# Double-buffered bf16 parts with semaphores per half, and a tail that takes all its row sums through the tensor engine

A Trainium2 kernel in raw Bass, reviewed for correctness before it was run.

## The reference

~~~python
import numpy as np
import jax
import jax.numpy as jnp
def _softmax(x, axis=-1):
    return jax.nn.softmax(x, axis=axis)
def _gelu(x):
    return jax.nn.gelu(x, approximate=True)
def _silu(x):
    return jax.nn.silu(x)
def _sigmoid(x):
    return jax.nn.sigmoid(x)
def _layernorm(x, axis=-1, eps=1e-05):
    m = jnp.mean(x, axis=axis, keepdims=True)
    v = jnp.var(x, axis=axis, keepdims=True)
    return (x - m) / jnp.sqrt(v + eps)
def _scatter_add(tgt, idx, src, axis=0):
    return tgt.at[idx].add(src)
def _segment_sum(src, seg, n):
    return jax.ops.segment_sum(src, seg, n)
kernel_name = 'mk_rec_standalone_d1_rec_r8_9c35a6'
def setup_inputs(seed: int=0):
    np.random.seed(seed)
    _w = jnp.asarray
    def _rec_inputs():
        import jax
        import jax.numpy as jnp
        _rk = jax.random.key(seed)
        r_goods = -6.35064e-05 + 0.99983 * jax.random.normal(jax.random.fold_in(_rk, 1), (2048, 200, 32), jnp.float32)
        r_candidate_ad = -0.00499425 + 1.0058 * jax.random.normal(jax.random.fold_in(_rk, 2), (2048, 32), jnp.float32)
        return (r_goods, r_candidate_ad)
    r_goods, r_candidate_ad = _rec_inputs()
    def _L0_rec_setup():
        import jax, jax.numpy as jnp
        import numpy as np
        B, N, K = (1024, 200, 32)
        HID = 36
        IN_DIM = K * (K + 2)
        key = jax.random.key(seed)
        ks = jax.random.split(key, 4)
        candidate_ad = jax.random.normal(ks[0], (B, K), dtype=jnp.float32)
        goods = jax.random.normal(ks[1], (B, N, K), dtype=jnp.float32)
        W1 = jax.random.normal(ks[2], (IN_DIM, HID), dtype=jnp.float32) * (1.0 / np.sqrt(IN_DIM))
        b1 = jnp.zeros((HID,), dtype=jnp.float32)
        W2 = jax.random.normal(ks[3], (HID, 1), dtype=jnp.float32) * (1.0 / np.sqrt(HID))
        b2 = jnp.zeros((1,), dtype=jnp.float32)
        return {'candidate_ad': candidate_ad, 'goods': goods, 'W1': W1, 'b1': b1, 'W2': W2, 'b2': b2}
    _L0_rec_all = _L0_rec_setup()
    _L0_rec_in = {k: v for k, v in _L0_rec_all.items() if k in ('W1', 'b1', 'W2', 'b2')}
    del _L0_rec_all
    return {'r_goods': r_goods, 'r_candidate_ad': r_candidate_ad, 'L0_rec_W1': _L0_rec_in['W1'], 'L0_rec_b1': _L0_rec_in['b1'], 'L0_rec_W2': _L0_rec_in['W2'], 'L0_rec_b2': _L0_rec_in['b2']}
def reference(r_goods, r_candidate_ad, L0_rec_W1, L0_rec_b1, L0_rec_W2, L0_rec_b2):
    import jax
    import jax.numpy as jnp
    def _L0_rec_ref(candidate_ad, goods, W1, b1, W2, b2):
        import jax, jax.numpy as jnp
        import numpy as np
        B, N, K = (1024, 200, 32)
        HID = 36
        IN_DIM = K * (K + 2)
        Bs, Ns, Ks = goods.shape
        outer = jnp.einsum('bi,bnj->bnij', candidate_ad, goods).reshape(Bs, Ns, Ks * Ks)
        k_b = jnp.broadcast_to(candidate_ad[:, None, :], (Bs, Ns, Ks))
        h1 = jnp.concatenate((k_b, goods, outer), axis=-1)
        act = jax.nn.sigmoid(h1 @ W1 + b1)
        weight = act @ W2 + b2
        out = jnp.sum(goods * weight, axis=1)
        return out
    y = _L0_rec_ref(r_candidate_ad, r_goods, L0_rec_W1, L0_rec_b1, L0_rec_W2, L0_rec_b2)
    return y
_drawn_inputs = setup_inputs
def setup_inputs(seed=0):
    import zlib
    import numpy as np
    out = dict(_drawn_inputs(seed))
    spreads = {'L0_rec_b1': (0.0, 0.352)}
    factors = {}
    for name, (base, spread) in spreads.items():
        noise = np.random.default_rng([zlib.crc32(name.encode()), seed]).standard_normal(out[name].shape)
        drawn = base * np.exp(spread * noise) if base else spread * noise
        out[name] = jnp.asarray(drawn.astype(out[name].dtype))
    for name, factor in factors.items():
        out[name] = (out[name] * factor).astype(out[name].dtype)
    return out
~~~

## The kernel before

This version passed the check below.

~~~python
from contextlib import ExitStack
import concourse.bass as bass
from concourse import mybir
F32 = mybir.dt.float32
BF16 = mybir.dt.bfloat16
ALU = mybir.AluOpType
ACT = mybir.ActivationFunctionType
P = 128
B, N, K, H = 2048, 200, 32, 36
Q = 4
HALF_H = H // 2
ROWS = 3 * H + HALF_H
DUO_B = 7
U = 4
DUOS = 294
UNITS = 2 * DUOS
TILES = UNITS // U
BLOCK = 4
COL_TILES = 4
DUOS_C = BLOCK * U // 2 // COL_TILES
SLOTS = 16
TURNS = TILES // SLOTS
REST = TILES - TURNS * SLOTS
TURN_BLOCKS = SLOTS // BLOCK
BLOCKS = TURNS * TURN_BLOCKS
ACT_SLOTS = 8
BD_SLOTS = 4
SUM_LAG = 2
LAG = 10
PARTS = 3
CUT_AT = BLOCK + 2
MOVE_AT = 12
WIDE = 1
WIDE_SLOTS = 2 * BLOCK
WIDEN_AT = (0, 1, 2, 3)
LOAD = 1
STORE = 8
W1_CHUNKS = 6
BANK = 512
C_QMASK = 0
C_B1 = C_QMASK + Q
C_B2 = C_B1 + 2
C_W1B = C_B2 + 1
C_W1A = C_W1B + H
C_W2 = C_W1A + 2 * P
C_ALL = C_W2 + DUOS_C * 2 * 32
def build(nc, goods_t, cand_t, w1_outer, small, spread, out_t):
    with ExitStack() as ctx:
        def sb(name, shape, dt=F32):
            return ctx.enter_context(nc.sbuf_tensor(name, shape, dt))
        def ps(name, shape):
            return ctx.enter_context(nc.psum_tensor(name, shape, F32))
        def sem(name):
            return ctx.enter_context(nc.semaphore(name))
        goods = sb("goods", [P, SLOTS, U, N])
        act = sb("act", [P, ACT_SLOTS, U, N])
        wb = sb("wb", [P, H, DUOS, 2])
        bd = sb("bd", [P, BD_SLOTS, U, ROWS])
        consts = sb("consts", [P, C_ALL])
        spread_sb = sb("spread_sb", [PARTS * 32, DUOS_C * 2, P], BF16)
        bias = sb("bias", [P, DUOS, 2])
        wsum = sb("wsum", [P, 2, N])
        wide = sb("wide", [P, WIDE_SLOTS, WIDE, N])
        left = sb("left", [P, N])
        parts = sb("parts", [P, PARTS, N], BF16)
        stack = sb("stack", [PARTS * 32, 2, COL_TILES, N], BF16)
        out_stage = sb("out_stage", [P, SLOTS * U])
        act_flat = act[:, :, :, :].rearrange("p t u n -> p (t u n)")
        w1_bd = act_flat[:, 0:H * P].rearrange("p (h c) -> p h c", h=H)
        cand = act_flat[:, H * P:H * P + UNITS].rearrange("p (a d) -> p a d", a=2)
        qmask = consts[:, C_QMASK:C_QMASK + Q]
        b1 = consts[:, C_B1:C_B1 + 2]
        b2 = consts[:, C_B2:C_B2 + 1]
        w1_goods = consts[:, C_W1B:C_W1B + H]
        w1_cand = consts[:, C_W1A:C_W1A + 2 * P].rearrange("p (a c) -> p a c", a=2)
        w2 = consts[:, C_W2:C_ALL].rearrange("p (v c) -> p v c", c=32)
        bias_flat = bias[:, :, :].rearrange("p d a -> p (d a)")
        z_ps = [[ps(f"z_ps{a}{b}", [P, BANK]) for b in range(2)] for a in range(2)]
        w_ps = [ps(f"w_ps{a}", [P, BANK]) for a in range(2)]
        spread_ps = [ps(f"spread_ps{a}", [P, BANK]) for a in range(2)]
        wb_ps = [z_ps[0][0], z_ps[0][1], z_ps[1][0], z_ps[1][1]]
        consts_loaded = sem("consts_loaded")
        cand_loaded = sem("cand_loaded")
        spread_loaded = sem("spread_loaded")
        w1_loaded = [sem(f"w1_loaded{i}") for i in range(W1_CHUNKS)]
        goods_loaded = [sem(f"goods_loaded{i}") for i in range(SLOTS // LOAD)]
        stack_loaded = [sem(f"stack_loaded{m}") for m in range(COL_TILES)]
        wide_loaded = [sem(f"wide_loaded{i}") for i in range(WIDE_SLOTS)]
        out_stored = [sem(f"out_stored{i}") for i in range(SLOTS // STORE)]
        wb_made = sem("wb_made")
        wb_kept = [sem("wb_kept0"), sem("wb_kept1")]
        bias_made = sem("bias_made")
        bias_kept = sem("bias_kept")
        bd_ready = sem("bd_ready")
        z_done = sem("z_done")
        act_done = sem("act_done")
        w_made = sem("w_made")
        w_kept = sem("w_kept")
        part_step = sem("part_step")
        spread_done = sem("spread_done")
        pooled = sem("pooled")
        block = ctx.enter_context(nc.Block())
        def turns(eng, step):
            for u in range(SLOTS):
                step(0, u)
            with eng.Fori(1, TURNS) as turn:
                for u in range(SLOTS):
                    step(turn, u)
        def reached(turn, u, least):
            return not isinstance(turn, int) or SLOTS * turn + u >= least
        @block.sync
        def _(sp):
            sp.dma_start(cand, cand_t[:, :, :]).then_inc(cand_loaded, 16)
            step_h = H // W1_CHUNKS
            for c in range(W1_CHUNKS):
                sp.dma_start(w1_bd[:, c * step_h:(c + 1) * step_h, :],
                             w1_outer[:, c * step_h:(c + 1) * step_h, :]).then_inc(w1_loaded[c], 16)
            def move(k, half):
                sp.wait_ge(part_step, 3 * k + 3)
                for m in range(COL_TILES):
                    sp.dma_start(stack[:, half, m, :], parts[32 * m:32 * m + 32, :, :]).then_inc(stack_loaded[m], 16)
            def widen(half, v):
                for w in range(WIDE):
                    row = 32 * (v % 2 * 2 + w) + DUO_B * (v // 2)
                    sp.dma_start(wide[:, BLOCK * half + v, w, :],
                                 wsum[row:row + Q, half, :].unsqueeze(1).broadcast_to([Q, K, N])
                                 ).then_inc(wide_loaded[BLOCK * half + v], 16)
            def moves(turn, u):
                first = (u - MOVE_AT) // BLOCK * BLOCK
                if reached(turn, u, MOVE_AT):
                    if u - MOVE_AT == first:
                        move(TURN_BLOCKS * turn + first // BLOCK, (first // BLOCK) % 2)
                    for v in range(BLOCK):
                        if WIDEN_AT[v] == (u - MOVE_AT - first) and (turn is not TURNS or first + v < REST):
                            widen((first // BLOCK) % 2, v)
            def store(turn, offset, tiles):
                tile = SLOTS * turn + offset
                sp.wait_ge(pooled, 2 * (tile + tiles))
                sp.dma_start(out_t[:, bass.ds(U * tile, U * tiles)],
                             out_stage[:, U * offset:U * (offset + tiles)]).then_inc(out_stored[offset // STORE], 16)
            def step(turn, u):
                moves(turn, u)
                if u % STORE == STORE - 1 and reached(turn, u, SLOTS):
                    store(turn - 1, u + 1 - STORE, STORE)
                if u % LOAD == 0:
                    load(turn, u, LOAD)
            def load(turn, u, tiles):
                tile = SLOTS * turn + u
                if reached(turn, u, SLOTS):
                    sp.wait_ge(pooled, 2 * (tile - SLOTS + tiles))
                sp.dma_start(goods[:, u:u + tiles, :, :].rearrange("p t s n -> p (t s n)"),
                             goods_t[:, bass.ds(tile, tiles), :].rearrange("p t n -> p (t n)")
                             ).then_inc(goods_loaded[u // LOAD], 16)
            turns(sp, step)
            for u in range(MOVE_AT + REST):
                if u < REST and u % LOAD == 0:
                    load(TURNS, u, min(LOAD, REST - u))
                moves(TURNS, u)
            store(TURNS - 1, 0, STORE)
            store(TURNS - 1, STORE, STORE)
            store(TURNS, 0, REST)
            sp.wait_ge(out_stored[0], 16 * (TURNS + 1))
            sp.wait_ge(out_stored[1], 16 * TURNS)
        @block.gpsimd
        def _(pool):
            pool.wait_ge(consts_loaded, 16)
            pool.wait_ge(wb_kept[0], H)
            pool.wait_ge(wb_kept[1], H)
            def step(turn, u):
                slot = u % BD_SLOTS
                tile = SLOTS * turn + u
                if reached(turn, u, BD_SLOTS):
                    pool.wait_ge(z_done, 2 * (tile - BD_SLOTS) + 2)
                src = wb[:, :, bass.ds(U // 2 * tile, U // 2), :].rearrange("p h d a -> p (d a) h")
                nc.gpsimd.tensor_tensor(
                    bd[:, slot, :, 0:3 * H].rearrange("p u (q h) -> p u q h", q=3),
                    src.unsqueeze(2).broadcast_to([P, U, 3, H]),
                    qmask[:, 0:3].unsqueeze(1).unsqueeze(3).broadcast_to([P, U, 3, H]), ALU.mult).then_inc(bd_ready, 1)
                for a in range(2):
                    src = wb[:, HALF_H * a:HALF_H * (a + 1), bass.ds(U // 2 * tile, U // 2), a]
                    nc.gpsimd.tensor_tensor(
                        bd[:, slot, a::2, 3 * H:ROWS], src.rearrange("p h d -> p d h"),
                        qmask[:, 3:4].unsqueeze(1).broadcast_to([P, U // 2, HALF_H]), ALU.mult).then_inc(bd_ready, 1)
            turns(pool, step)
            for u in range(REST):
                step(TURNS, u)
        @block.tensor
        def _(pe):
            pe.wait_ge(cand_loaded, 16)
            for h in range(H):
                if h % (H // W1_CHUNKS) == 0:
                    pe.wait_ge(w1_loaded[h // (H // W1_CHUNKS)], 16)
                for a in range(2):
                    if h >= 2:
                        pe.wait_ge(wb_kept[a], h - 1)
                    nc.tensor.matmul(wb_ps[2 * (h % 2) + a][:, 0:DUOS], w1_bd[:, h, :], cand[:, a, :],
                                     start=True, stop=True).then_inc(wb_made, 1)
            pe.wait_ge(consts_loaded, 16)
            for a in range(2):
                nc.tensor.matmul(spread_ps[a][:, 0:DUOS], w1_cand[:, a, :], cand[:, a, :],
                                 start=True, stop=True).then_inc(bias_made, 1)
            pe.wait_ge(spread_loaded, 16)
            pe.wait_ge(bias_kept, 2)
            def row_sums(turn, v, a, tiles=2):
                tile = SLOTS * turn + v
                k = TURN_BLOCKS * turn + v // BLOCK
                if a == 0:
                    pe.wait_ge(act_done, 2 * (tile + tiles))
                    if v % BLOCK == 0 and (not isinstance(k, int) or k >= 2):
                        pe.wait_ge(w_kept, 2 * (k - 1))
                d = v % BLOCK // 2
                short = isinstance(tile, int) and tile + 2 > TILES
                for m in range(U // 2 * tiles):
                    last = nc.tensor.matmul(w_ps[v // BLOCK % 2][32 * m:32 * m + 32, 0:N], w2[0:ROWS, 2 * d + a, :],
                                            act[0:ROWS, (v + m // 2) % ACT_SLOTS, m % 2 * 2 + a, :],
                                            start=(d == 0 and a == 0),
                                            stop=(a == 1 and (d == DUOS_C - 1 or isinstance(tile, int)
                                                              and tile + 2 * tiles > TILES)),
                                            skip_group_check=True)
                last.then_inc(w_made, 1)
            def spread_half(turn, v, half):
                k = TURN_BLOCKS * turn + v // BLOCK
                tile = SLOTS * turn + v
                m, d = v % 2 * 2 + half, v % BLOCK // 2
                if v % BLOCK < 2:
                    pe.wait_ge(stack_loaded[m], 16 * (k + 1))
                if not isinstance(tile, int) or tile >= 1:
                    pe.wait_ge(pooled, 2 * (tile - 1) + half + 1)
                for a in range(1 if half < WIDE else 0, 2):
                    last = nc.tensor.matmul(spread_ps[half][:, N * a:N * a + N], spread_sb[:, 2 * d + a, :],
                                            stack[:, (v // BLOCK) % 2, m, :], start=True, stop=True)
                last.then_inc(spread_done, 1)
            def products(turn, u, half):
                tile = SLOTS * turn + u
                if half == 0:
                    if u % LOAD == 0:
                        pe.wait_ge(goods_loaded[u // LOAD], 16 * (turn + 1))
                    pe.wait_ge(bd_ready, 3 * tile + 3)
                if reached(turn, u, 2):
                    pe.wait_ge(act_done, 2 * (tile - 2) + half + 1)
                for a in range(2):
                    last = nc.tensor.matmul(z_ps[u % 2][half][0:ROWS, N * a:N * a + N],
                                            bd[:, u % BD_SLOTS, 2 * half + a, :], goods[:, u, 2 * half + a, :],
                                            start=True, stop=True)
                last.then_inc(z_done, 1)
            def step(turn, u):
                for half in range(2):
                    if reached(turn, u, LAG):
                        spread_half(turn, u - LAG, half)
                    products(turn, u, half)
                if reached(turn, u, SUM_LAG):
                    row_sums(turn, u - 2 - u % 2, u % 2)
            turns(pe, step)
            for u in range(REST):
                step(TURNS, u)
            row_sums(TURNS, 0, 1)
            for a in range(2):
                row_sums(TURNS, 2, a, tiles=1)
            for u in range(REST, LAG + REST):
                for half in range(2):
                    spread_half(TURNS, u - LAG, half)
        @block.scalar
        def _(sc):
            sc.dma_start(consts[:, :], small[:, :]).then_inc(consts_loaded, 16)
            sc.dma_start(spread_sb[:, :, :], spread[:, :, :]).then_inc(spread_loaded, 16)
            sc.wait_ge(consts_loaded, 16)
            for h in range(H):
                sc.wait_ge(wb_made, 2 * h + 2)
                nc.scalar.activation(wb[:, h, :, 1], wb_ps[2 * (h % 2) + 1][:, 0:DUOS], ACT.Identity,
                                     bias=w1_goods[:, h:h + 1]).then_inc(wb_kept[1], 1)
            sc.wait_ge(bias_kept, 2)
            def keep(k, bank, made=BLOCK):
                sc.wait_ge(w_made, BLOCK * k + made)
                if not isinstance(k, int) or k >= 1:
                    for m in range(COL_TILES):
                        sc.wait_ge(stack_loaded[m], 16 * k)
                nc.scalar.activation(wsum[:, bank, :], w_ps[bank][:, 0:N], ACT.Identity, bias=b2).then_inc(w_kept, 1)
                nc.scalar.activation(parts[:, 0, :], w_ps[bank][:, 0:N], ACT.Identity, bias=b2).then_inc(w_kept, 1)
            def step(turn, u):
                tile = SLOTS * turn + u
                if u % 4 == 0 and reached(turn, u, ACT_SLOTS):
                    sc.wait_ge(w_made, tile + 4 - ACT_SLOTS)
                for half in range(2):
                    sc.wait_ge(z_done, 2 * tile + half + 1)
                    for a in range(2):
                        last = nc.scalar.activation(act[0:ROWS, u % ACT_SLOTS, 2 * half + a, :],
                                                    z_ps[u % 2][half][0:ROWS, N * a:N * a + N], ACT.Sigmoid,
                                                    bias=bias_flat[0:ROWS, bass.ds(U * tile + 2 * half + a, 1)])
                    last.then_inc(act_done, 1)
                first = u + 1 - CUT_AT
                if first % BLOCK == 0 and reached(turn, u, CUT_AT - 1):
                    keep(TURN_BLOCKS * turn + first // BLOCK, first // BLOCK % 2)
            turns(sc, step)
            for u in range(REST):
                step(TURNS, u)
            keep(BLOCKS, 0, REST + 1)
        @block.vector
        def _(dve):
            dve.wait_ge(consts_loaded, 16)
            for h in range(H):
                dve.wait_ge(wb_made, 2 * h + 1)
                nc.vector.tensor_scalar(wb[:, h, :, 0], wb_ps[2 * (h % 2)][:, 0:DUOS], w1_goods[:, h:h + 1], None,
                                        ALU.add).then_inc(wb_kept[0], 1)
            for a in range(2):
                dve.wait_ge(bias_made, a + 1)
                nc.vector.tensor_scalar(bias[:, :, a], spread_ps[a][:, 0:DUOS], b1[:, a:a + 1], None,
                                        ALU.add).then_inc(bias_kept, 1)
            def cut(k, half):
                dve.wait_ge(w_kept, 2 * k + 2)
                nc.vector.tensor_tensor(left[:, :], wsum[:, half, :], parts[:, 0, :], ALU.subtract).then_inc(part_step, 1)
                dve.wait_ge(part_step, 3 * k + 1)
                nc.vector.tensor_copy(parts[:, 1, :], left[:, :]).then_inc(part_step, 1)
                dve.wait_ge(part_step, 3 * k + 2)
                nc.vector.tensor_tensor(parts[:, 2, :], left[:, :], parts[:, 1, :],
                                        ALU.subtract).then_inc(part_step, 1)
            def visits(turn, v):
                return SLOTS // WIDE_SLOTS * turn + v // WIDE_SLOTS
            def pool_tile(turn, v):
                tile = SLOTS * turn + v
                if v % STORE == 0 and (not isinstance(tile, int) or tile >= SLOTS):
                    dve.wait_ge(out_stored[v // STORE % 2], 16 * (turn + v // SLOTS))
                for half in range(2):
                    if half == 0:
                        dve.wait_ge(wide_loaded[v % WIDE_SLOTS], 16 * (WIDE * (visits(turn, v)) + WIDE))
                    dve.wait_ge(spread_done, 2 * tile + half + 1)
                    for a in range(2):
                        unit = 2 * half + a
                        column = v % SLOTS * U + unit
                        if half < WIDE and a == 0:
                            sums = wide[:, v % WIDE_SLOTS, half, :]
                        else:
                            sums = spread_ps[half][:, N * a:N * a + N]
                        last = nc.vector.tensor_tensor_reduce(
                            goods[:, v % SLOTS, unit, :], sums, goods[:, v % SLOTS, unit, :],
                            1.0, 0.0, ALU.mult, ALU.add, out_stage[:, column:column + 1])
                    last.then_inc(pooled, 1)
            def step(turn, u):
                if reached(turn, u, LAG):
                    pool_tile(turn, u - LAG)
                first = u - CUT_AT
                if first % BLOCK == 0 and reached(turn, u, CUT_AT):
                    cut(TURN_BLOCKS * turn + first // BLOCK, first // BLOCK % 2)
            turns(dve, step)
            for u in range(LAG + REST):
                pool_tile(TURNS, u - LAG)
                if u == CUT_AT - BLOCK:
                    cut(BLOCKS - 1, 1)
                if u == CUT_AT - 1:
                    cut(BLOCKS, 0)
def kernel(r_goods, r_candidate_ad, L0_rec_W1, L0_rec_b1, L0_rec_W2, L0_rec_b2):
    import numpy as np
    import concourse.bacc as bacc
    from concourse.bass_utils import run_bass_kernel_spmd
    f32 = np.float32
    w1 = np.asarray(L0_rec_W1)
    b1 = np.asarray(L0_rec_b1)
    w2 = np.asarray(L0_rec_W2)[:, 0]
    w1_cand, w1_goods, w1_out = w1[:K], w1[K:2 * K], w1[2 * K:].reshape(K, K, H)
    batch_of = np.array([[DUO_B * d + (q if a == 0 else 4 + q if q < 3 else 3) for q in range(Q)]
                         for d in range(DUOS) for a in range(2)])
    goods = np.zeros((DUO_B * DUOS, N, K), f32)
    goods[:B] = np.asarray(r_goods)
    cands = np.zeros((DUO_B * DUOS, K), f32)
    cands[:B] = np.asarray(r_candidate_ad)
    goods_t = np.ascontiguousarray(goods[batch_of].transpose(1, 3, 0, 2)).reshape(P, TILES, U * N)
    cand_t = np.ascontiguousarray(
        cands[batch_of].reshape(DUOS, 2, Q, K).transpose(2, 3, 1, 0)).reshape(P, 2, DUOS)
    w1_outer = np.zeros((Q, K, H, Q, K), f32)
    w1a = np.zeros((Q, K, 2, P), f32)
    b1c = np.zeros((P, 2), f32)
    w2c = np.zeros((P, DUOS_C, 2, 32), f32)
    qmask = np.zeros((Q, K, Q), f32)
    spread = np.zeros((32, PARTS, DUOS_C, 2, Q, K), mybir.dt.np(BF16))
    for q in range(Q):
        w1_outer[q, :, :, q, :] = w1_out.transpose(0, 2, 1)
        qmask[q, :, q] = 1.0
        for a in range(2):
            hs = slice(0, H) if q < 3 else slice(HALF_H * a, HALF_H * (a + 1))
            rows = slice(H * q, H * q + H) if q < 3 else slice(3 * H, ROWS)
            w1a[q, :, a, rows] = w1_cand[:, hs]
            b1c[rows, a] = b1[hs]
            for d in range(DUOS_C):
                batch = DUO_B * d + batch_of[a, q]
                w2c[rows, d, a, batch] = w2[hs]
                spread[batch, :, d, a, q, :] = 1.0
    small = np.zeros((P, C_ALL), f32)
    small[:, C_QMASK:C_B1] = qmask.reshape(P, Q)
    small[:, C_B1:C_B2] = b1c
    small[:, C_B2] = np.asarray(L0_rec_b2)[0]
    small[:, C_W1B:C_W1A] = np.tile(w1_goods, (Q, 1))
    small[:, C_W1A:C_W2] = w1a.reshape(P, 2 * P)
    small[:, C_W2:C_ALL] = w2c.reshape(P, DUOS_C * 2 * 32)
    nc = bacc.Bacc("TRN2", target_bir_lowering=False, num_devices=1)
    arrays, args = {}, []
    for name, a in (("goods_t", goods_t), ("cand_t", cand_t), ("w1_outer", w1_outer.reshape(P, H, P)),
                    ("small", small), ("spread", spread.reshape(PARTS * 32, DUOS_C * 2, P))):
        arrays[name] = a
        args.append(nc.dram_tensor(name, a.shape, mybir.dt.from_np(a.dtype), kind="ExternalInput").ap())
    out_t = nc.dram_tensor("out_t", (P, UNITS), F32, kind="ExternalOutput").ap()
    build(nc, *args, out_t)
    r = run_bass_kernel_spmd(nc, [arrays], core_ids=[0])
    got = np.asarray(r.results[0]["out_t"]).reshape(Q, K, DUOS, 2).transpose(2, 3, 0, 1)
    batches = np.concatenate((got[:, 0], got[:, 1, 0:3]), axis=1)
    return np.ascontiguousarray(batches.reshape(DUO_B * DUOS, K)[:B])
~~~

## The change

The change loosens the coupling between successive blocks of four tiles. `parts` gets two halves and `stack_loaded` one semaphore set per half, so `keep` for a block waits only for the move two blocks earlier instead of the previous one. For the last tiles, `by_dma` returns 0, so they skip the broadcast DMA into `wide` and use a spread matmul for all four units. The final `cut` is also issued one tile earlier, which shortens the drain of the pipeline.

~~~diff
--- before.py
+++ after.py
@@ -31,9 +31,8 @@
 CUT_AT = BLOCK + 2
 MOVE_AT = 12
 WIDE = 1
 WIDE_SLOTS = 2 * BLOCK
-WIDEN_AT = (0, 1, 2, 3)
 LOAD = 1
 STORE = 8
 W1_CHUNKS = 6
 BANK = 512
@@ -61,9 +60,9 @@
         bias = sb("bias", [P, DUOS, 2])
         wsum = sb("wsum", [P, 2, N])
         wide = sb("wide", [P, WIDE_SLOTS, WIDE, N])
         left = sb("left", [P, N])
-        parts = sb("parts", [P, PARTS, N], BF16)
+        parts = sb("parts", [P, 2, PARTS, N], BF16)
         stack = sb("stack", [PARTS * 32, 2, COL_TILES, N], BF16)
         out_stage = sb("out_stage", [P, SLOTS * U])
         act_flat = act[:, :, :, :].rearrange("p t u n -> p (t u n)")
         w1_bd = act_flat[:, 0:H * P].rearrange("p (h c) -> p h c", h=H)
@@ -83,9 +82,9 @@
         cand_loaded = sem("cand_loaded")
         spread_loaded = sem("spread_loaded")
         w1_loaded = [sem(f"w1_loaded{i}") for i in range(W1_CHUNKS)]
         goods_loaded = [sem(f"goods_loaded{i}") for i in range(SLOTS // LOAD)]
-        stack_loaded = [sem(f"stack_loaded{m}") for m in range(COL_TILES)]
+        stack_loaded = [[sem(f"stack_loaded{i}{m}") for m in range(COL_TILES)] for i in range(2)]
         wide_loaded = [sem(f"wide_loaded{i}") for i in range(WIDE_SLOTS)]
         out_stored = [sem(f"out_stored{i}") for i in range(SLOTS // STORE)]
         wb_made = sem("wb_made")
         wb_kept = [sem("wb_kept0"), sem("wb_kept1")]
@@ -107,33 +106,36 @@
                 for u in range(SLOTS):
                     step(turn, u)
         def reached(turn, u, least):
             return not isinstance(turn, int) or SLOTS * turn + u >= least
+        def moved(turn, b):
+            return 16 * (TURN_BLOCKS // 2 * turn + b // 2 + 1)
+        def by_dma(turn, v):
+            return 0 if isinstance(turn, int) and SLOTS * turn + v >= SLOTS * TURNS - BLOCK else WIDE
         @block.sync
         def _(sp):
             sp.dma_start(cand, cand_t[:, :, :]).then_inc(cand_loaded, 16)
             step_h = H // W1_CHUNKS
             for c in range(W1_CHUNKS):
                 sp.dma_start(w1_bd[:, c * step_h:(c + 1) * step_h, :],
                              w1_outer[:, c * step_h:(c + 1) * step_h, :]).then_inc(w1_loaded[c], 16)
-            def move(k, half):
-                sp.wait_ge(part_step, 3 * k + 3)
+            def move(turn, b):
+                sp.wait_ge(part_step, 3 * (TURN_BLOCKS * turn + b) + 3)
                 for m in range(COL_TILES):
-                    sp.dma_start(stack[:, half, m, :], parts[32 * m:32 * m + 32, :, :]).then_inc(stack_loaded[m], 16)
-            def widen(half, v):
-                for w in range(WIDE):
+                    sp.dma_start(stack[:, b % 2, m, :],
+                                 parts[32 * m:32 * m + 32, b % 2, :, :]).then_inc(stack_loaded[b % 2][m], 16)
+            def widen(half, v, units):
+                for w in range(units):
                     row = 32 * (v % 2 * 2 + w) + DUO_B * (v // 2)
                     sp.dma_start(wide[:, BLOCK * half + v, w, :],
                                  wsum[row:row + Q, half, :].unsqueeze(1).broadcast_to([Q, K, N])
                                  ).then_inc(wide_loaded[BLOCK * half + v], 16)
             def moves(turn, u):
-                first = (u - MOVE_AT) // BLOCK * BLOCK
                 if reached(turn, u, MOVE_AT):
-                    if u - MOVE_AT == first:
-                        move(TURN_BLOCKS * turn + first // BLOCK, (first // BLOCK) % 2)
-                    for v in range(BLOCK):
-                        if WIDEN_AT[v] == (u - MOVE_AT - first) and (turn is not TURNS or first + v < REST):
-                            widen((first // BLOCK) % 2, v)
+                    b, v = (u - MOVE_AT) // BLOCK, (u - MOVE_AT) % BLOCK
+                    if v == 0:
+                        move(turn, b)
+                    widen(b % 2, v, by_dma(turn, BLOCK * b + v))
             def store(turn, offset, tiles):
                 tile = SLOTS * turn + offset
                 sp.wait_ge(pooled, 2 * (tile + tiles))
                 sp.dma_start(out_t[:, bass.ds(U * tile, U * tiles)],
@@ -151,9 +153,9 @@
                 sp.dma_start(goods[:, u:u + tiles, :, :].rearrange("p t s n -> p (t s n)"),
                              goods_t[:, bass.ds(tile, tiles), :].rearrange("p t n -> p (t n)")
                              ).then_inc(goods_loaded[u // LOAD], 16)
             turns(sp, step)
-            for u in range(MOVE_AT + REST):
+            for u in range(MOVE_AT + 1):
                 if u < REST and u % LOAD == 0:
                     load(TURNS, u, min(LOAD, REST - u))
                 moves(TURNS, u)
             store(TURNS - 1, 0, STORE)
@@ -218,16 +220,15 @@
                                                               and tile + 2 * tiles > TILES)),
                                             skip_group_check=True)
                 last.then_inc(w_made, 1)
             def spread_half(turn, v, half):
-                k = TURN_BLOCKS * turn + v // BLOCK
                 tile = SLOTS * turn + v
                 m, d = v % 2 * 2 + half, v % BLOCK // 2
                 if v % BLOCK < 2:
-                    pe.wait_ge(stack_loaded[m], 16 * (k + 1))
+                    pe.wait_ge(stack_loaded[v // BLOCK % 2][m], moved(turn, v // BLOCK))
                 if not isinstance(tile, int) or tile >= 1:
                     pe.wait_ge(pooled, 2 * (tile - 1) + half + 1)
-                for a in range(1 if half < WIDE else 0, 2):
+                for a in range(1 if half < by_dma(turn, v) else 0, 2):
                     last = nc.tensor.matmul(spread_ps[half][:, N * a:N * a + N], spread_sb[:, 2 * d + a, :],
                                             stack[:, (v // BLOCK) % 2, m, :], start=True, stop=True)
                 last.then_inc(spread_done, 1)
             def products(turn, u, half):
@@ -268,15 +269,15 @@
                 sc.wait_ge(wb_made, 2 * h + 2)
                 nc.scalar.activation(wb[:, h, :, 1], wb_ps[2 * (h % 2) + 1][:, 0:DUOS], ACT.Identity,
                                      bias=w1_goods[:, h:h + 1]).then_inc(wb_kept[1], 1)
             sc.wait_ge(bias_kept, 2)
-            def keep(k, bank, made=BLOCK):
-                sc.wait_ge(w_made, BLOCK * k + made)
-                if not isinstance(k, int) or k >= 1:
+            def keep(turn, b, made=BLOCK):
+                sc.wait_ge(w_made, BLOCK * (TURN_BLOCKS * turn + b) + made)
+                if not isinstance(turn, int) or TURN_BLOCKS * turn + b >= 2:
                     for m in range(COL_TILES):
-                        sc.wait_ge(stack_loaded[m], 16 * k)
-                nc.scalar.activation(wsum[:, bank, :], w_ps[bank][:, 0:N], ACT.Identity, bias=b2).then_inc(w_kept, 1)
-                nc.scalar.activation(parts[:, 0, :], w_ps[bank][:, 0:N], ACT.Identity, bias=b2).then_inc(w_kept, 1)
+                        sc.wait_ge(stack_loaded[b % 2][m], moved(turn, b - 2))
+                for kept in (wsum[:, b % 2, :], parts[:, b % 2, 0, :]):
+                    nc.scalar.activation(kept, w_ps[b % 2][:, 0:N], ACT.Identity, bias=b2).then_inc(w_kept, 1)
             def step(turn, u):
                 tile = SLOTS * turn + u
                 if u % 4 == 0 and reached(turn, u, ACT_SLOTS):
                     sc.wait_ge(w_made, tile + 4 - ACT_SLOTS)
@@ -288,13 +289,13 @@
                                                     bias=bias_flat[0:ROWS, bass.ds(U * tile + 2 * half + a, 1)])
                     last.then_inc(act_done, 1)
                 first = u + 1 - CUT_AT
                 if first % BLOCK == 0 and reached(turn, u, CUT_AT - 1):
-                    keep(TURN_BLOCKS * turn + first // BLOCK, first // BLOCK % 2)
+                    keep(turn, first // BLOCK)
             turns(sc, step)
             for u in range(REST):
                 step(TURNS, u)
-            keep(BLOCKS, 0, REST + 1)
+            keep(TURNS, 0, REST + 1)
         @block.vector
         def _(dve):
             dve.wait_ge(consts_loaded, 16)
             for h in range(H):
@@ -304,30 +305,31 @@
             for a in range(2):
                 dve.wait_ge(bias_made, a + 1)
                 nc.vector.tensor_scalar(bias[:, :, a], spread_ps[a][:, 0:DUOS], b1[:, a:a + 1], None,
                                         ALU.add).then_inc(bias_kept, 1)
-            def cut(k, half):
+            def cut(turn, b):
+                k, half = TURN_BLOCKS * turn + b, b % 2
                 dve.wait_ge(w_kept, 2 * k + 2)
-                nc.vector.tensor_tensor(left[:, :], wsum[:, half, :], parts[:, 0, :], ALU.subtract).then_inc(part_step, 1)
+                nc.vector.tensor_tensor(left[:, :], wsum[:, half, :], parts[:, half, 0, :], ALU.subtract).then_inc(part_step, 1)
                 dve.wait_ge(part_step, 3 * k + 1)
-                nc.vector.tensor_copy(parts[:, 1, :], left[:, :]).then_inc(part_step, 1)
+                nc.vector.tensor_copy(parts[:, half, 1, :], left[:, :]).then_inc(part_step, 1)
                 dve.wait_ge(part_step, 3 * k + 2)
-                nc.vector.tensor_tensor(parts[:, 2, :], left[:, :], parts[:, 1, :],
+                nc.vector.tensor_tensor(parts[:, half, 2, :], left[:, :], parts[:, half, 1, :],
                                         ALU.subtract).then_inc(part_step, 1)
             def visits(turn, v):
                 return SLOTS // WIDE_SLOTS * turn + v // WIDE_SLOTS
             def pool_tile(turn, v):
                 tile = SLOTS * turn + v
                 if v % STORE == 0 and (not isinstance(tile, int) or tile >= SLOTS):
                     dve.wait_ge(out_stored[v // STORE % 2], 16 * (turn + v // SLOTS))
                 for half in range(2):
-                    if half == 0:
-                        dve.wait_ge(wide_loaded[v % WIDE_SLOTS], 16 * (WIDE * (visits(turn, v)) + WIDE))
+                    if half < by_dma(turn, v):
+                        dve.wait_ge(wide_loaded[v % WIDE_SLOTS], 16 * (WIDE * visits(turn, v) + half + 1))
                     dve.wait_ge(spread_done, 2 * tile + half + 1)
                     for a in range(2):
                         unit = 2 * half + a
                         column = v % SLOTS * U + unit
-                        if half < WIDE and a == 0:
+                        if half < by_dma(turn, v) and a == 0:
                             sums = wide[:, v % WIDE_SLOTS, half, :]
                         else:
                             sums = spread_ps[half][:, N * a:N * a + N]
                         last = nc.vector.tensor_tensor_reduce(
@@ -338,16 +340,16 @@
                 if reached(turn, u, LAG):
                     pool_tile(turn, u - LAG)
                 first = u - CUT_AT
                 if first % BLOCK == 0 and reached(turn, u, CUT_AT):
-                    cut(TURN_BLOCKS * turn + first // BLOCK, first // BLOCK % 2)
+                    cut(turn, first // BLOCK)
             turns(dve, step)
             for u in range(LAG + REST):
                 pool_tile(TURNS, u - LAG)
                 if u == CUT_AT - BLOCK:
-                    cut(BLOCKS - 1, 1)
-                if u == CUT_AT - 1:
-                    cut(BLOCKS, 0)
+                    cut(TURNS, -1)
+                if u == REST + 1:
+                    cut(TURNS, 0)
 def kernel(r_goods, r_candidate_ad, L0_rec_W1, L0_rec_b1, L0_rec_W2, L0_rec_b2):
     import numpy as np
     import concourse.bacc as bacc
     from concourse.bass_utils import run_bass_kernel_spmd
~~~

## The check

The check is the build for the chip, then a run in the instruction-level simulator with its race detector on. The run must end, and the outputs must be finite and agree with the reference within bounds. The ways it can end:

A. it passes
B. a data race: two accesses to the same memory (SBUF, PSUM or DRAM) that nothing orders, a PSUM bank conflict among them
C. a semaphore race: a wait that different increments can meet, or an increment or clear that is not ordered with a wait and can change what the wait sees
D. deadlock or hang: instructions wait on each other for ever, whether the build finds the cycle, the simulator stops, or the run times out
E. NaN or inf turns up in an output or on the way
F. wrong values: finite, but they differ from the reference by more than the check allows
G. a read of memory that was never written or still holds another tile's data, or an access out of bounds
H. the build refuses the kernel: no space, an operand or instruction that the hardware rules do not allow, or a check of the builder such as low-precision accumulation
I. the chip stops the program with an error

## The review, before the run

**Counts.** `moved(turn, b)` is 16·(k//2+1) for block k = 4·turn+b, which matches one DMA per parity semaphore every second block. `keep` uses `b - 2`, and block 2 is the first to wait, for 16. A second move on a semaphore cannot be in flight: move k needs cut k, which needs keep k, which waited for move k−2. Safe.

**`by_dma`.** It returns 0 only for an int turn and tile ≥ 140. The Fori steps reach tile 133, so SP, PE and DVE agree on every tile. SP's shortened `range(MOVE_AT + 1)` ends at move 36, and no widen is lost. `wide_loaded` waits 16·(tile//8+1), as before.

**`parts`.** `keep` k rewrites half k%2 after move k−2 has completed. Cut k follows keep k. Safe.

**`left`.** In the loop, cut k comes after `pool_tile(4k-4)`, which needs move k−1 and so all of cut k−1. In the tail, cut 36 comes after `pool_tile` of tile 138, whose spread waits on `pooled` for the first half of tile 137, which DVE issues after all of cut 35. That write after a read is ordered too.

**Space, shapes, hangs.** SBUF comes to about 189 KB per partition and fits. The source of the move is still [32, 3, 200]. `keep` waits are weaker than before, and cut 36 needs only keep 36 and move 34, both already reachable. No cycle.

**Numerics.** The tail's unit 0 now uses the three-part bf16 sum already used for the other units.

**`wsum` reuse (doubtful).** `keep` k overwrites `wsum[:, b % 2, :]`, which the four widens of block k−2 read.
- The last of them, tile 4k−5, is issued at SP step 4k+7 and reads rows 71–74.
- Before, `keep` waited for move k−1 (SP step 4k+8), which sits behind that widen in the same queue. The Trainium skill's DMA page says a later descriptor's completion implies that an earlier one on that queue of the engine has finished reading.
- Now `keep` waits for move k−2 (SP step 4k+4), which is issued before all four widens.
- The other path is `w_made` ≥ 4k+4, from PE step 4k+5. There `spread_half` of tile 4k−5 waits `pooled >= 2 * (tile - 1) + half + 1`, so tile 4k−6 is pooled and its widen is complete.
- `goods_loaded` at that step reaches only SP step 4k+5. Nothing covers the widen of tile 4k−5.
- With k = 2, the widen of tile 3 and the rewrite of `wsum[:, 0, :]` have no order. The widen is normally issued several tiles earlier, so values would probably be right, but only by timing.

**`stack` reuse in the tail (doubtful).** Move 36 overwrites `stack[:, 0, m, :]`, last read for block 34, tiles 136–139.
- In the loop, SP's load wait on `pooled` protects this. The tail has no loads after u = 2, so only `part_step` ≥ 111 from cut 36 remains.
- The old `u == CUT_AT - 1` is 5, after `pool_tile` of tile 139.
- The new `u == REST + 1` is 4, after `pool_tile(TURNS, -6)`, tile 138.
- PE's spread for tile 139 reads m = 2 and 3 of that half, and its second half starts only once `pooled` is 278. It therefore runs beside cut 36. No semaphore orders those reads before the DMA write.

**Other reuse.** `wide` slot 3 (tiles 131 and 139) is ordered by cut 34, which follows `pool_tile` of tile 132. `spread_ps` is guarded by `pooled` per half.

The place that deserves the least trust is the `keep` wait, `sc.wait_ge(stack_loaded[b % 2][m], moved(turn, b - 2))`, because it used to protect `wsum` as well as `parts`. The early cut 36 is next. Both are missing orders between accesses to the same SBUF bytes. A detector that looks only at overlap in simulated time could let both pass.

Chances: A 19, B 72, C 3, D 2, E 0, F 2, G 1, H 1, I 0.

Forecast: B.

## The result

The version failed with a data race.

~~~text
RaceCondition: Single-core race (core 0)
WRITE(wsum) without proper synchronization with prior op READ(wsum) that updates wide_loaded3 to 16, but this WRITE only waited on wide_loaded3 >= 0. The prior op is SDMA packets on HWDGE queue of SP (qSPDynamicHW) engines 0,1,2,3 (#29 on engine 0).
Prior Instruction I-82 :  SP DMACopy out=[dt.float32@wide_set+600:[[1600, 128], [1, 1], [1, 200]]] in=[dt.float32@wsum_set+28400:[[400, 4], [0, 32], [1, 200]]] queue=qSPDynamicHW mode=Copy oob_is_err=True cce_op=AluOpType.bypass single_packet=False ant_dge_precooked=False  update:S[wide_loaded3]+=16
Current Instruction I-2150 : ACT Activation wait:S[stack_loaded03]>=16 out=[dt.float32@wsum_set:[[400, 128], [1, 200]]] in=[dt.float32@w_ps0_set:[[512, 128], [1, 200]], dt.float32@consts_set+6:[[427, 128], [1, 1]], 1, 0] func=ActivationFunctionType.Identity  update:S[w_kept]++1
~~~

## The repair

A later version passed the same check. Against the failing version:

~~~diff
--- before.py
+++ after.py
@@ -26,7 +26,7 @@
 ACT_SLOTS = 8
 BD_SLOTS = 4
 SUM_LAG = 2
-LAG = 10
+LAG = 9
 PARTS = 3
 CUT_AT = BLOCK + 2
 MOVE_AT = 12
@@ -58,7 +58,7 @@
         consts = sb("consts", [P, C_ALL])
         spread_sb = sb("spread_sb", [PARTS * 32, DUOS_C * 2, P], BF16)
         bias = sb("bias", [P, DUOS, 2])
-        wsum = sb("wsum", [P, 2, N])
+        wsum = sb("wsum", [P, TURN_BLOCKS, N])
         wide = sb("wide", [P, WIDE_SLOTS, WIDE, N])
         left = sb("left", [P, N])
         parts = sb("parts", [P, 2, PARTS, N], BF16)
@@ -123,18 +123,19 @@
                 for m in range(COL_TILES):
                     sp.dma_start(stack[:, b % 2, m, :],
                                  parts[32 * m:32 * m + 32, b % 2, :, :]).then_inc(stack_loaded[b % 2][m], 16)
-            def widen(half, v, units):
+            def widen(b, v, units):
+                slot = BLOCK * (b % 2) + v
                 for w in range(units):
                     row = 32 * (v % 2 * 2 + w) + DUO_B * (v // 2)
-                    sp.dma_start(wide[:, BLOCK * half + v, w, :],
-                                 wsum[row:row + Q, half, :].unsqueeze(1).broadcast_to([Q, K, N])
-                                 ).then_inc(wide_loaded[BLOCK * half + v], 16)
+                    sp.dma_start(wide[:, slot, w, :],
+                                 wsum[row:row + Q, b % TURN_BLOCKS, :].unsqueeze(1).broadcast_to([Q, K, N])
+                                 ).then_inc(wide_loaded[slot], 16)
             def moves(turn, u):
                 if reached(turn, u, MOVE_AT):
                     b, v = (u - MOVE_AT) // BLOCK, (u - MOVE_AT) % BLOCK
                     if v == 0:
                         move(turn, b)
-                    widen(b % 2, v, by_dma(turn, BLOCK * b + v))
+                    widen(b, v, by_dma(turn, BLOCK * b + v))
             def store(turn, offset, tiles):
                 tile = SLOTS * turn + offset
                 sp.wait_ge(pooled, 2 * (tile + tiles))
@@ -275,7 +276,7 @@
                 if not isinstance(turn, int) or TURN_BLOCKS * turn + b >= 2:
                     for m in range(COL_TILES):
                         sc.wait_ge(stack_loaded[b % 2][m], moved(turn, b - 2))
-                for kept in (wsum[:, b % 2, :], parts[:, b % 2, 0, :]):
+                for kept in (wsum[:, b % TURN_BLOCKS, :], parts[:, b % 2, 0, :]):
                     nc.scalar.activation(kept, w_ps[b % 2][:, 0:N], ACT.Identity, bias=b2).then_inc(w_kept, 1)
             def step(turn, u):
                 tile = SLOTS * turn + u
@@ -309,7 +310,7 @@
             def cut(turn, b):
                 k, half = TURN_BLOCKS * turn + b, b % 2
                 dve.wait_ge(w_kept, 2 * k + 2)
-                nc.vector.tensor_tensor(left[:, :], wsum[:, half, :], parts[:, half, 0, :], ALU.subtract).then_inc(part_step, 1)
+                nc.vector.tensor_tensor(left[:, :], wsum[:, b % TURN_BLOCKS, :], parts[:, half, 0, :], ALU.subtract).then_inc(part_step, 1)
                 dve.wait_ge(part_step, 3 * k + 1)
                 nc.vector.tensor_copy(parts[:, half, 1, :], left[:, :]).then_inc(part_step, 1)
                 dve.wait_ge(part_step, 3 * k + 2)
~~~

## Which parts matter

Each of these was run through the same check:

- only the part of the repair at lines 137 to 137 (from `widen(b % 2, v, by_dma(turn, BLOCK * b + v))`) of the failing version: was refused by the build ("IndexError: index -12 for dimension 1 is out of range [0, 8) for [128, 8, 1, 200]. Note bass does not support negative indexing. /   line 107, in turns: step(turn, u) /   line 144, in step: moves(turn, u)")
- only the part of the repair at lines 278 to 278 (from `for kept in (wsum[:, b % 2, :], parts[:, b % 2, 0, :]):`) of the failing version: was refused by the build ("IndexError: index 2 for dimension 1 is out of range [0, 2) for [128, 2, 200]. Note bass does not support negative indexing. /   line 294, in _: turns(sc, step) /   line 104, in turns: step(0, u)")
- only the part of the repair at lines 312 to 312 (from `nc.vector.tensor_tensor(left[:, :], wsum[:, half, :], parts[:, half, 0`) of the failing version: was refused by the build ("IndexError: index 2 for dimension 1 is out of range [0, 2) for [128, 2, 200]. Note bass does not support negative indexing. /   line 345, in _: turns(dve, step) /   line 104, in turns: step(0, u)")
- the repair without its part at lines 29 to 29 (from `LAG = 10`) of the failing version: failed with a data race ("RaceCondition: Single-core race (core 0) / WRITE(stack) without proper synchronization with prior op READ(stack) which is PE instruction #1668, but this WRITE is only synchronized with PE instructions through #1667. The current op is SDMA packets on HWDGE queue of SP (qSPDynamicHW) engines 0,1,2,3,4,5,6,7,8,9,10,11,12,13,14,15 (#456 on engine 0). / Prior Instruction I-1921 :  PE Matmult wait:S[pooled]>=277 out=[dt.float32@spread_ps0_set+200:[[512, 128], [1, 200]]] in=[dt.bfloat16@stack_set+400:[[1600, 96], [1, 200]], dt.bfloat16@spread_sb_set+384:[[512, ")
- the repair without its part at lines 61 to 61 (from `wsum = sb("wsum", [P, 2, N])`) of the failing version: was refused by the build ("IndexError: index 2 for dimension 1 is out of range [0, 2) for [128, 2, 200]. Note bass does not support negative indexing. /   line 107, in turns: step(turn, u) /   line 145, in step: moves(turn, u)")
- the repair without its part at lines 126 to 131 (from `def widen(half, v, units):`) of the failing version: was refused by the build ("IndexError: index -12 for dimension 1 is out of range [0, 8) for [128, 8, 1, 200]. Note bass does not support negative indexing. /   line 107, in turns: step(turn, u) /   line 144, in step: moves(turn, u)")

## Why

**The fault.** `keep(turn, b)` writes `wsum[:, b % 2, :]`. The four widens of block k−2 (k = `TURN_BLOCKS * turn + b`) read that half by DMA through `wsum[row:row + Q, half, :]`. Two waits of `keep` could order the write after those reads, and neither does.

- **The stack wait.** Before the change, `sc.wait_ge(stack_loaded[m], 16 * k)` meant that move k−1 had completed, issued at SP step 4k+8. The widens of block k−2 are issued at SP steps 4k+4 to 4k+7, ahead of it on the same queue. The Trainium skill's "DMA: Bandwidth & Descriptors" says a later descriptor's completion on an engine's queue implies that an earlier one has finished reading. The new wait, `moved(turn, b - 2)`, names move k−2 at SP step 4k+4. That is enough for `parts`, but the move is issued before all four widens.
- **The `w_made` wait.** It asks for 4k+4, reached (for every block before 36) at PE step 4k+5. There `spread_half` handles tile 4k−5 and waits only until tile 4k−6 is pooled. The widen of tile 4k−5 is not covered.

**The message.** `stack_loaded03` >= 16 belongs to move 0, so the writer is keep of block 2, at ACT step 13. The reader starts at 28400 = 71 · 400, that is row 71, half 0. It writes `wide` at +600, slot 3, so it is the widen of tile 3, SP step 15. PE step 13 reaches spread of tile 3, which proves only tile 2 pooled. Hence "only waited on wide_loaded3 >= 0".

**A second race.** `cut(TURNS, 0)` moved from `u == CUT_AT - 1` to `u == REST + 1`, which is 4. With LAG 10 it follows pool of tile 138, so move 36 may overwrite half 0 of `stack` while PE still reads it for tile 139. The repair without line 29 reports this. `pooled` >= 277 is half 0 of tile 139, `stack_set+400` is m = 2, and `spread_sb_set+384` is row 3. The lines involved are the same in the failing version, whose check had already stopped at `wsum`.

**The repair.**
- `wsum` gets `TURN_BLOCKS` = 4 slots, indexed by `b % TURN_BLOCKS` in `widen`, `keep` and `cut`. `keep` k then overwrites block k−4, whose last widen is at SP step 4k−1, ahead of move k−2 in the queue. This is a real order. In the run without line 29 the `wsum` report no longer appears.
- `LAG = 9` puts `cut(TURNS, 0)` after pool of tile 139, which waits for PE's last read of that `stack` half. That run shows it is needed.
- The `wsum` edits depend on each other. Each of the three tried alone, and the repair without line 61 or without lines 126 to 131, was refused by the build with an index error. Those runs say nothing about races. `slot = BLOCK * (b % 2) + v` only keeps the old `wide` index.

**Not settled.** `LAG = 9` alone was not run. By count, PE step 4k+5 would then prove tile 4k−5 pooled, so the loop's keeps would be ordered. Keep of block 36 waits for `w_made` = 148, when spread has reached tile 137 and only tile 136 is proven pooled. The widens of tiles 137 to 139 would still be unordered with two slots. The repair without line 278 or without line 312 was not run either.

## On a chip

A chip could be harmed: if the ACT write lands while the DMA still reads rows 71 to 74, `wide` receives sums of a later block and the output is wrong with no error. This rests on the code and on the Trainium skill's "Trainium Architecture — The Big Picture", which says engines synchronise only through semaphores and that unsynchronised access to one memory is a real hazard. No run shows that the timing is ever close enough for it to happen.

## The review in hindsight

The review was right in letter and in place. The deciding step was to ask what the old `keep` wait had protected besides `parts`. It set the last widen at SP step 4k+7 against move k−2 at step 4k+4, then closed the `w_made` path by counting `pooled` to tile 4k−6. Its example, tile 3 against the rewrite of `wsum[:, 0, :]` at k = 2, is exactly the pair in the tool's message.

Its second doubt, `stack` under the early cut 36, was confirmed by the repair run without `LAG = 9`.

One gap is real: the count for `wsum` stops at the loop. The tail's `keep(TURNS, 0, REST + 1)` waits for a `w_made` value reached while spread is further behind. By count it leaves more of block 34's widens uncovered than a loop keep does. That affects how far a repair must go, not the forecast.

## What to carry to other kernels

When a wait is relaxed because its buffer has been doubled, list every other buffer the old wait also protected, including reads by DMAs queued ahead of the one it names. Here the wait on move k−1 also covered the widens' reads of `wsum`, and doubling `parts` did nothing for those. When a tail step is moved earlier, recount which reads its new position proves finished. A first race report may hide a second, as the run without `LAG = 9` showed.
